# A change to a kernel

A Trainium2 kernel in Tile for eight cores. Each change is traced through the code before it is run; then its result is given, and at the end why.

## The inputs

From the reference program:

~~~python
kernel_name = 'mk_decoder_preln_d1_seqx_r8_d22f24'
~~~

The reference program's inputs, by name, type and shape, before any split over the cores:

~~~text
x: bfloat16 [16, 128, 256]
ctx_1024: bfloat16 [16, 128, 128]
fside_BxSx2_0: bfloat16 [16, 128, 2]
L0_attn_q_w: bfloat16 [256, 256]
L0_attn_q_b: bfloat16 [256]
L0_attn_k_w: bfloat16 [16, 256]
L0_attn_k_b: bfloat16 [16]
L0_attn_v_w: bfloat16 [16, 256]
L0_attn_v_b: bfloat16 [16]
L0_attn_o_w: bfloat16 [256, 256]
L0_attn_o_b: bfloat16 [256]
L0_xattn_Wq: bfloat16 [256, 256]
L0_xattn_Wkv: bfloat16 [128, 512]
L0_xattn_Wout: bfloat16 [256, 256]
L0_xattn_bout: bfloat16 [256]
L0_ffn_router_w: bfloat16 [16, 256]
L0_ffn_w_gate: bfloat16 [16, 256, 176]
L0_ffn_w_up: bfloat16 [16, 256, 176]
L0_ffn_w_down: bfloat16 [16, 176, 256]
L0_ffn_sh_gate: bfloat16 [256, 704]
L0_ffn_sh_up: bfloat16 [256, 704]
L0_ffn_sh_down: bfloat16 [704, 256]
L0_ffn_sh_gate_w: bfloat16 [256, 1]
~~~

## The kernel

This version passes the check below. Lines that stand in the diff are not repeated here, as marked.

~~~python
import numpy as np
import ml_dtypes
import concourse.bass as bass
from concourse import mybir
BF = mybir.dt.bfloat16
F32 = mybir.dt.float32
I32 = mybir.dt.int32
# ... lines 8 to 17 stand in the diff
    return {
        "x": (R8, None, None),
        "ctx_1024": (R8, None, None),
        "fside_BxSx2_0": (R8, None, None),
# ... lines 22 to 47 stand in the diff
        tc.tile_pool(name="psA", bufs=2, space=bass.MemoryType.PSUM) as psA,
        tc.tile_pool(name="psB", bufs=4, space=bass.MemoryType.PSUM) as psB,
    ):
        def load(eng, shape, src, name, dt=BF):
            t = cp.tile(shape, dt, name=name)
            eng.dma_start(out=t[:], in_=src)
            return t
# ... lines 55 to 366 stand in the diff
            cT = wp.tile([17, 256], BF, name="cT", tag="cT")
            nc.vector.tensor_copy(cT[:], cps[:].rearrange("p b t -> p (b t)"))
            cbp = pst("cbp", (P, 2, 256))
            nc.tensor.matmul(cbp[:, 0, :], sel, cT[:], start=True, stop=True)
# ... lines 371 to 404 stand in the diff
        nc.vector.scalar_tensor_tensor(ok2[:], fl, D_HI, ok1[:], OP.is_le, OP.mult)
        okr = wp.tile([P, 1], BF, name="okr")
        with nc.allow_low_precision("0/1 flags"):
            nc.vector.tensor_reduce(okr[:], ok2[:], axis=AX.X, op=OP.min)
        onec = wp.tile([P, 1], BF, name="onec")
        nc.vector.memset(onec[:], 1.0)
        cnt = pst("cnt", (1, 1))
        nc.tensor.matmul(cnt[:], okr[:], onec[:], start=True, stop=True)
        cnti = cp.tile([1, 1], I32, name="cnti")
# ... lines 414 to 420 stand in the diff
                every[:].rearrange("p r b h -> p r (b h)"), mine[:].rearrange("p b h -> p (b h)"),
                remote_sem=recv, repeat="R p f -> S p R f")
            cc.wait_inc(recv, inc, acquire=[every[:]])
        nc.sync.dma_start(out=out.rearrange("(r b) t h -> t r b h", b=2), in_=every[:])
~~~

## The check

Each version is built for the chip and then run in the instruction-level simulator with its race detector on. The run must end, and the outputs must be finite and agree with the reference within bounds. A version can fail by a data race, a semaphore race, a deadlock, NaN or inf, wrong values, a read of memory that it has not written, or a refusal by the build. The simulator fills memory that was never written with NaN and refuses most reads of bytes that still belong to an earlier tile. Tile gives a tile its slot at its first write; tiles of one tag take their slots in the order in which the code first writes them, while other ready work may be reordered; a deadlock over slots is found when the kernel is built.

## Change 1, to the kernel above

~~~diff
--- before.py
+++ after.py
@@ -8,10 +8,11 @@
 ACT = mybir.ActivationFunctionType
 OP = mybir.AluOpType
 AX = mybir.AxisListType
+ET = mybir.EngineType
 R8 = ("core_a", "core_b", "hbm")
 P = 128
 EPS = 1e-5
-NEG = -30000.0
+NEG = -1e30
 D_LO, D_HI = 1e-25, 1e25
 TWO_PI = 6.283185
 def input_shard_spec():
@@ -22,26 +23,20 @@
     }
 def _consts():
     p = np.arange(P)
-    c = np.zeros((P, 1024), np.float32)
+    c = np.zeros((P, 528), np.float32)
     c[:, 0:128] = np.eye(P)
     c[:, 128:256] = np.where(p[:, None] > p[None, :], NEG, 0.0)
-    c[:, 256:384] = np.where(p[None, :] > p[:, None], NEG, 0.0)
-    c[:16, 384:512] = (p[None, :] // 8) == np.arange(16)[:, None]
-    c[16, 512:640] = 1.0
-    c[:, 640:896] = 1.0
-    f = np.zeros((P, 16), np.float32)
+    c[:16, 256:384] = (p[None, :] // 8) == np.arange(16)[:, None]
+    c[16, 384:512] = 1.0
     for h in range(2):
-        f[:, h] = (p // 16) % 2 == h
+        c[:, 512 + h] = (p // 16) % 2 == h
     for h in range(4):
-        f[:, 2 + h] = (p // 8) % 4 == h
-    f[:, 6] = -0.5
-    return c.astype(ml_dtypes.bfloat16), f
+        c[:, 514 + h] = (p // 8) % 4 == h
+    return c.astype(ml_dtypes.bfloat16)
 def kernel(tc, ins, outs):
     nc = tc.nc
     out = outs[0]
-    cb, cf = _consts()
-    cb_d = nc.inline_tensor(cb, name="kc_bf")
-    cf_d = nc.inline_tensor(cf, name="kc_f32")
+    cb_d = nc.inline_tensor(_consts(), name="kc_bf")
     with (
         tc.tile_pool(name="const", bufs=1) as cp,
         tc.tile_pool(name="work", bufs=1) as wp,
@@ -55,312 +50,328 @@
         def dram(name, off, ap):
             return bass.AP(ins[name], off, ap)
         x_sb = load(nc.sync, [P, 2, 256], ins["x"].rearrange("b t h -> t b h"), "x_sb")
-        cbt = load(nc.scalar, [P, 1024], cb_d[:, :], "cbt")
-        cft = load(nc.scalar, [P, 16], cf_d[:, :], "cft", F32)
-        pos = load(nc.scalar, [P, 2, 2], ins["fside_BxSx2_0"].rearrange("b t p -> t b p"), "pos")
+        cbt = load(nc.scalar, [P, 528], cb_d[:, :], "cbt")
         qw = load(nc.sync, [P, 2, 256], ins["L0_attn_q_w"].rearrange("(m p) i -> p m i", p=P), "qw")
-        kwr = cp.tile([P, 256], BF, name="kwr")
-        for i in range(8):
-            (nc.sync if i % 2 else nc.scalar).dma_start(out=kwr[16 * i:16 * i + 16, :], in_=ins["L0_attn_k_w"][:, :])
-        vw = load(nc.sync, [16, 256], ins["L0_attn_v_w"][:, :], "vw")
-        bias = cp.tile([1, 1024], BF, name="bias")
-        nc.scalar.dma_start(out=bias[:, 0:256], in_=ins["L0_attn_q_b"][:].unsqueeze(0))
-        nc.scalar.dma_start(out=bias[:, 256:272], in_=ins["L0_attn_v_b"][:].unsqueeze(0))
-        nc.scalar.dma_start(out=bias[:, 512:768], in_=ins["L0_attn_o_b"][:].unsqueeze(0))
-        nc.scalar.dma_start(out=bias[:, 768:1024], in_=ins["L0_xattn_bout"][:].unsqueeze(0))
-        kb = load(nc.scalar, [1, 16], ins["L0_attn_k_b"][:].unsqueeze(0), "kb")
+        kwr = load(nc.scalar, [P, 256], dram("L0_attn_k_w", 0, [[0, 8], [256, 16], [1, 256]]), "kwr")
+        pos = load(nc.sync, [P, 2, 2], ins["fside_BxSx2_0"].rearrange("b t p -> t b p"), "pos")
+        vw = load(nc.scalar, [16, 256], ins["L0_attn_v_w"][:, :], "vw")
+        qb = load(nc.scalar, [P, 2], dram("L0_attn_q_b", 0, [[1, P], [P, 2]]), "qb")
+        kb = load(nc.gpsimd, [P, 1], dram("L0_attn_k_b", 0, [[0, 8], [1, 16], [1, 1]]), "kb")
+        vb = load(nc.gpsimd, [P, 16], dram("L0_attn_v_b", 0, [[0, P], [1, 16]]), "vb")
         ctx = load(nc.sync, [P, 2, 128], ins["ctx_1024"].rearrange("b t h -> t b h"), "ctx")
-        wkv = load(nc.sync, [P, 512], ins["L0_xattn_Wkv"][:, :], "wkv")
+        wkv = load(nc.scalar, [P, 512], ins["L0_xattn_Wkv"][:, :], "wkv")
         ow = load(nc.sync, [P, 2, 256], ins["L0_attn_o_w"].rearrange("(m p) i -> p m i", p=P), "ow")
         wq = load(nc.sync, [P, 2, 256], ins["L0_xattn_Wq"].rearrange("(k p) o -> p k o", p=P), "wq")
+        ob = load(nc.gpsimd, [P, 256], dram("L0_attn_o_b", 0, [[0, P], [1, 256]]), "ob")
+        bo = load(nc.gpsimd, [P, 256], dram("L0_xattn_bout", 0, [[0, P], [1, 256]]), "bo")
+        rw = load(nc.gpsimd, [16, 256], ins["L0_ffn_router_w"][:, :], "rw")
+        sgw = load(nc.gpsimd, [P, 2], ins["L0_ffn_sh_gate_w"].rearrange("(k p) o -> p (k o)", k=2), "sgw")
         wo = load(nc.sync, [P, 2, 256], ins["L0_xattn_Wout"].rearrange("(k p) o -> p k o", p=P), "wo")
-        rw = load(nc.sync, [16, 256], ins["L0_ffn_router_w"][:, :], "rw")
-        sgw = load(nc.sync, [P, 2], ins["L0_ffn_sh_gate_w"].rearrange("(k p) o -> p (k o)", k=2), "sgw")
+        shg = load(nc.sync, [P, 2, 704], ins["L0_ffn_sh_gate"].rearrange("(k p) i -> p k i", k=2), "shg")
+        shu = load(nc.sync, [P, 2, 704], ins["L0_ffn_sh_up"].rearrange("(k p) i -> p k i", k=2), "shu")
         wg = cp.tile([P, 2, 16, 176], BF, name="wg")
         wu = cp.tile([P, 2, 16, 176], BF, name="wu")
-        for k in range(2):
-            for t, n in ((wg, "L0_ffn_w_gate"), (wu, "L0_ffn_w_up")):
+        for t, n in ((wg, "L0_ffn_w_gate"), (wu, "L0_ffn_w_up")):
+            for k in range(2):
                 nc.sync.dma_start(out=t[:, k], in_=ins[n][:, k * P:(k + 1) * P, :].rearrange("e p i -> p e i"))
-        shg = load(nc.sync, [P, 2, 704], ins["L0_ffn_sh_gate"].rearrange("(k p) i -> p k i", k=2), "shg")
-        shu = load(nc.sync, [P, 2, 704], ins["L0_ffn_sh_up"].rearrange("(k p) i -> p k i", k=2), "shu")
         wd = cp.tile([P, 28, 256], BF, name="wd")
+        nc.sync.dma_start(out=wd[:, 22:27, :], in_=ins["L0_ffn_sh_down"][0:640].rearrange("(t p) h -> p t h", p=P))
+        nc.sync.dma_start(out=wd[64:128, 27, :], in_=ins["L0_ffn_sh_down"][640:704])
         nc.sync.dma_start(out=wd[:, 0:22, :], in_=dram("L0_ffn_w_down", 0, [[22 * 256, P], [256, 22], [1, 256]]))
-        nc.sync.dma_start(out=wd[:, 22:27, :], in_=ins["L0_ffn_sh_down"][0:640].rearrange("(t p) h -> p t h", p=P))
-        nc.vector.memset(wd[0:64, 27, :], 0.0)
-        nc.sync.dma_start(out=wd[64:128, 27, :], in_=ins["L0_ffn_sh_down"][640:704])
         ident = cbt[:, 0:128]
         maskT = cbt[:, 128:256]
-        mask = cbt[:, 256:384]
-        sel = cbt[0:17, 384:512]
-        sel2 = cbt[0:17, 512:640]
-        ones = cbt[0:1, 640:896]
-        bd2 = cft[:, 0:2]
-        bd4 = cft[:, 2:6]
-        mhalf = cft[:, 6:7]
+        sel = cbt[0:17, 256:384]
+        sel2 = cbt[0:17, 384:512]
         def pst(name, shape=(P, 512), dt=F32, tag="mm"):
             return psB.tile(list(shape), dt, name=name, tag=tag)
-        def transpose_to(dst, blocks, eng):
-            n = len(blocks)
-            ps = pst("tp", (P, n, P), BF)
+        def transposes(blocks):
+            ps = pst("tp", (P, len(blocks), P), BF)
             for i, b in enumerate(blocks):
                 r = b.shape[0]
                 nc.tensor.transpose(ps[:, i, 0:r], b, ident[0:r, 0:r])
-            r = blocks[0].shape[0]
-            src = ps[:, :, 0:r]
-            if eng is nc.scalar:
-                nc.scalar.copy(dst, src)
-            else:
-                eng.tensor_copy(dst, src)
-        ang = wp.tile([P, 2, 2, 2, 2], F32, name="ang")
-        for cs in range(2):
-            for hf in range(2):
-                f = (10000.0 ** (-hf / 2.0)) / (2 * np.pi)
-                nc.vector.tensor_scalar(ang[:, :, cs, :, hf], pos[:], float(f), 0.25 if cs == 0 else 0.0, OP.mult, OP.add)
-        angf = ang[:].rearrange("p a b c d -> p (a b c d)")
-        ki = wp.tile([P, 16], I32, name="ki")
-        nc.vector.tensor_copy(ki[:], angf)
-        kf = wp.tile([P, 16], F32, name="kf")
-        nc.vector.tensor_copy(kf[:], ki[:])
-        nc.vector.tensor_sub(kf[:], angf, kf[:])
-        cs4 = wp.tile([P, 2, 2, 4], BF, name="cs4")
-        nc.scalar.activation(cs4[:].rearrange("p a b c -> p (a b c)"), kf[:], ACT.Sin, scale=TWO_PI)
-        nc.scalar.preload_act_table_set("natural_log_exp_and_others")
-        csx = wp.tile([P, 4, 16, 4, 2], BF, name="csx")
-        for i in range(4):
-            nc.gpsimd.tensor_copy(
-                csx[:, i], cs4[:, i // 2, i % 2].unsqueeze(1).unsqueeze(3).broadcast_to([P, 16, 4, 2])
-            )
-        csT = cp.tile([P, 2, 2, 128], BF, name="csT")
-        ps = pst("tpc", (P, 2, 2, P), BF)
-        for b in range(2):
-            for cs in range(2):
-                nc.tensor.transpose(ps[:, cs, b, :], csx[:, b * 2 + cs].rearrange("p a b c -> p (a b c)"), ident)
-        nc.vector.tensor_copy(csT[:], ps[:])
-        cosT = csT[:, 0].rearrange("p b t -> p (b t)")
-        sinT = csT[:, 1].rearrange("p b t -> p (b t)")
+            return ps
+        bdf = cp.tile([P, 6], F32, name="bdf")
+        kbf = cp.tile([P, 1], F32, name="kbf")
+        mhalf = cp.tile([P, 1], F32, name="mhalf")
+        qbf = cp.tile([P, 2], F32, name="qbf")
         qwT = cp.tile([P, 2, 256], BF, name="qwT")
-        transpose_to(qwT[:].rearrange("p k (m o) -> p (k m) o", m=2), [qw[:, m, k * P:(k + 1) * P] for k in range(2) for m in range(2)], nc.vector)
         kwT = cp.tile([P, 2, 128], BF, name="kwT")
-        transpose_to(kwT[:], [kwr[:, k * P:(k + 1) * P] for k in range(2)], nc.vector)
         vwT = cp.tile([P, 2, 16], BF, name="vwT")
-        transpose_to(vwT[:], [vw[:, k * P:(k + 1) * P] for k in range(2)], nc.vector)
         owT = cp.tile([P, 2, 256], BF, name="owT")
-        transpose_to(owT[:].rearrange("p k (m o) -> p (k m) o", m=2), [ow[:, m, k * P:(k + 1) * P] for k in range(2) for m in range(2)], nc.vector)
         rw17 = cp.tile([P, 2, 17], BF, name="rw17")
-        rwv = rw[:].rearrange("e (k p) -> e k p", k=2)
-        transpose_to(rw17[:, :, 0:16], [rwv[:, k, :] for k in range(2)], nc.vector)
-        nc.vector.tensor_copy(rw17[:, :, 16], sgw[:])
-        kbr = cp.tile([1, 8, 16], BF, name="kbr")
-        nc.gpsimd.tensor_copy(kbr[:], kb[:].unsqueeze(1).broadcast_to([1, 8, 16]))
-        def rot(dst, src, n):
+        wqr = cp.tile([P, 2, 256], BF, name="wqr")
+        wkr = cp.tile([P, 256], BF, name="wkr")
+        csT = cp.tile([P, 2, 2, P], BF, name="csT")
+        ctxT = cp.tile([P, 2, P], BF, name="ctxT")
+        kBD4 = cp.tile([P, 4, 2, 256], BF, name="kBD4")
+        va1 = cp.tile([P, 2, 17], BF, name="va1")
+        va2 = cp.tile([P, 2, 32, 9], BF, name="va2")
+        xo = cp.tile([P, 2, 256], F32, name="xo")
+        flag = cp.tile([P, 2, 48], F32, name="flag")
+        mine = cp.tile([P, 2, 256], BF, name="mine")
+        every = cp.tile([P, 8, 2, 256], BF, name="every")
+        e20 = cp.tile([P, 2, 20], F32, name="e20")
+        bd2 = bdf[:, 0:2]
+        bd4 = bdf[:, 2:6]
+        def rot(dst, src):
             s = src.rearrange("p (n two) -> p n two", two=2)
             d = dst.rearrange("p (n two) -> p n two", two=2)
             nc.gpsimd.tensor_scalar_mul(d[:, :, 0], s[:, :, 1], -1.0)
             nc.gpsimd.tensor_copy(d[:, :, 1], s[:, :, 0])
-        wqr = cp.tile([P, 2, 256], BF, name="wqr")
-        rot(wqr[:].rearrange("p k o -> p (k o)"), wq[:].rearrange("p k o -> p (k o)"), 256)
-        wkr = cp.tile([P, 256], BF, name="wkr")
-        rot(wkr[:], wkv[:, 0:256], 128)
-        ctxT = cp.tile([P, 2, 128], BF, name="ctxT")
-        transpose_to(ctxT[:], [ctx[:, b, :] for b in range(2)], nc.vector)
-        ctxTf = ctxT[:].rearrange("p b t -> p (b t)")
-        def rope(dst, w_of, wr_of, nk, rhs_of, tag):
-            a = pst("ra", (P, 2, 256))
-            r = pst("rb", (P, 2, 256))
-            for t, w in ((a, w_of), (r, wr_of)):
-                for m in range(2):
-                    for k in range(nk):
-                        nc.tensor.matmul(t[:, m, :], w(k, m), rhs_of(k), start=(k == 0), stop=(k == nk - 1))
-            t1 = wp.tile([P, 2, 256], BF, name="t1" + tag)
-            t2 = wp.tile([P, 2, 256], BF, name="t2" + tag)
-            nc.vector.tensor_mul(t1[:], a[:], cosT.unsqueeze(1).broadcast_to([P, 2, 256]))
-            nc.vector.tensor_mul(t2[:], r[:], sinT.unsqueeze(1).broadcast_to([P, 2, 256]))
-            nc.vector.tensor_add(dst, t1[:], t2[:])
-        kr = wp.tile([P, 2, 256], BF, name="kr")
-        rope(kr[:], lambda k, m: wkv[:, m * P:(m + 1) * P], lambda k, m: wkr[:, m * P:(m + 1) * P], 1, lambda k: ctxTf, "k")
-        kBD4 = cp.tile([P, 4, 2, 256], BF, name="kBD4")
-        for h in range(4):
-            nc.vector.tensor_scalar_mul(kBD4[:, h], kr[:], bd4[:, h:h + 1])
-        va2 = cp.tile([P, 2, 32, 9], BF, name="va2")
-        nc.gpsimd.memset(va2[:, :, :, 8:9], 1.0)
-        for b in range(2):
-            ps = pst("v2", (P, 256))
-            nc.tensor.matmul(ps[:], ctxT[:, b, :], wkv[:, 256:512], start=True, stop=True)
-            nc.vector.tensor_copy(va2[:, b, :, 0:8], ps[:].rearrange("p (h d) -> p h d", d=8))
-        flag_parts = cp.tile([P, 2, 48], F32, name="flag_parts")
+        def prep():
+            nc.vector.tensor_copy(bdf[:], cbt[:, 512:518])
+            nc.vector.tensor_copy(kbf[:], kb[:])
+            nc.vector.tensor_copy(qbf[:], qb[:])
+            nc.gpsimd.memset(mhalf[:], -0.5)
+            nc.gpsimd.memset(va1[:, :, 16:17], 1.0)
+            nc.gpsimd.memset(va2[:, :, :, 8:9], 1.0)
+            nc.gpsimd.memset(wd[0:64, 27, :], 0.0)
+            nc.gpsimd.memset(e20[:, :, 16:20], 0.0)
+            ps = transposes([qw[:, m, k * P:(k + 1) * P] for k in range(2) for m in range(2)])
+            nc.scalar.copy(qwT[:].rearrange("p k (m o) -> p (k m) o", m=2), ps[:])
+            ps = transposes([kwr[:, k * P:(k + 1) * P] for k in range(2)] + [vw[:, k * P:(k + 1) * P] for k in range(2)])
+            nc.scalar.copy(kwT[:], ps[:, 0:2, :])
+            nc.scalar.copy(vwT[:], ps[:, 2:4, 0:16])
+            yield
+            ang = wp.tile([P, 2, 2, 2, 2], F32, name="ang")
+            for cs in range(2):
+                for hf in range(2):
+                    f = (10000.0 ** (-hf / 2.0)) / (2 * np.pi)
+                    nc.vector.tensor_scalar(ang[:, :, cs, :, hf], pos[:], float(f), 0.25 if cs == 0 else 0.0, OP.mult, OP.add)
+            angf = ang[:].rearrange("p a b c d -> p (a b c d)")
+            ki = wp.tile([P, 16], I32, name="ki")
+            nc.vector.tensor_copy(ki[:], angf)
+            kf = wp.tile([P, 16], F32, name="kf")
+            nc.vector.tensor_copy(kf[:], ki[:])
+            nc.vector.tensor_sub(kf[:], angf, kf[:])
+            cs4 = wp.tile([P, 2, 2, 4], BF, name="cs4")
+            nc.scalar.activation(cs4[:].rearrange("p a b c -> p (a b c)"), kf[:], ACT.Sin, scale=TWO_PI)
+            nc.scalar.preload_act_table_set("natural_log_exp_and_others")
+            csx = wp.tile([P, 4, 16, 4, 2], BF, name="csx")
+            for i in range(4):
+                nc.gpsimd.tensor_copy(csx[:, i], cs4[:, i // 2, i % 2].unsqueeze(1).unsqueeze(3).broadcast_to([P, 16, 4, 2]))
+            yield
+            ps = transposes([ow[:, m, k * P:(k + 1) * P] for k in range(2) for m in range(2)])
+            nc.scalar.copy(owT[:].rearrange("p k (m o) -> p (k m) o", m=2), ps[:])
+            ps = transposes([ctx[:, b, :] for b in range(2)])
+            nc.scalar.copy(ctxT[:], ps[:])
+            rot(wkr[:], wkv[:, 0:256])
+            for b in range(2):
+                nc.gpsimd.tensor_add(xo[:, b], x_sb[:, b], ob[:])
+            rot(wqr[:].rearrange("p k o -> p (k o)"), wq[:].rearrange("p k o -> p (k o)"))
+            yield
+            ps = pst("tpc", (P, 2, 2, P), BF)
+            for b in range(2):
+                for cs in range(2):
+                    nc.tensor.transpose(ps[:, cs, b, :], csx[:, b * 2 + cs].rearrange("p a b c -> p (a b c)"), ident)
+            nc.vector.tensor_copy(csT[:], ps[:])
+            yield
+            ctxTf = ctxT[:].rearrange("p b t -> p (b t)")
+            kr = wp.tile([P, 2, 256], BF, name="kr")
+            for m in range(2):
+                ps = pst("kr", (P, 2, 256))
+                nc.tensor.matmul(ps[:, 0, :], wkv[:, m * P:(m + 1) * P], ctxTf, start=True, stop=True)
+                nc.tensor.matmul(ps[:, 1, :], wkr[:, m * P:(m + 1) * P], ctxTf, start=True, stop=True)
+                t = wp.tile([P, 2, 256], BF, name="tk", tag="tk", bufs=2)
+                nc.vector.tensor_mul(t[:], ps[:], csT[:].rearrange("p c b t -> p c (b t)"))
+                nc.gpsimd.tensor_add(kr[:, m], t[:, 0], t[:, 1])
+                for h in range(4):
+                    nc.gpsimd.tensor_scalar_mul(kBD4[:, h, m], kr[:, m], bd4[:, h:h + 1])
+                yield
+            for b in range(2):
+                ps = pst("v2", (P, 256))
+                nc.tensor.matmul(ps[:], ctxT[:, b, :], wkv[:, 256:512], start=True, stop=True)
+                nc.scalar.copy(va2[:, b, :, 0:8], ps[:].rearrange("p (h d) -> p h d", d=8))
+            yield
+            rwv = rw[:].rearrange("e (k p) -> e k p", k=2)
+            ps = transposes([rwv[:, k, :] for k in range(2)])
+            nc.scalar.copy(rw17[:, :, 0:16], ps[:, :, 0:16])
+            nc.gpsimd.tensor_copy(rw17[:, :, 16], sgw[:])
+            yield
         def layernorm(dst, src, b):
-            st = wp.tile([P, 6], F32, name="st", tag="st", bufs=4)
+            st = wp.tile([P, 6], F32, name="st", tag=f"st{b}", bufs=2)
             nc.vector.bn_stats(st[:], src)
-            mv = wp.tile([P, 2], F32, name="mv", tag="mv", bufs=4)
+            mv = wp.tile([P, 2], F32, name="mv", tag=f"mv{b}", bufs=2)
             nc.vector.bn_aggr(mv[:], st[:])
-            rs = wp.tile([P, 2], F32, name="rs", tag="rs", bufs=4)
+            rs = wp.tile([P, 2], F32, name="rs", tag=f"rs{b}", bufs=2)
             nc.vector.tensor_scalar_add(rs[:, 0:1], mv[:, 1:2], EPS)
-            nc.gpsimd.tensor_tensor(rs[:, 1:2], rs[:, 0:1], mhalf, OP.pow)
+            nc.gpsimd.tensor_tensor(rs[:, 1:2], rs[:, 0:1], mhalf[:], OP.pow)
             nc.vector.tensor_scalar(dst, src, mv[:, 0:1], rs[:, 1:2], OP.subtract, OP.mult)
-        def softmax_exact(pT, q_of, kfull, nh, scale, masked, strip_heads):
-            for h in range(nh):
-                lhs, rhs, dst = q_of(h), kfull(h), strip_heads(h)
-                ps = pst("xs", (P, P))
-                if masked:
-                    nc.tensor.matmul(ps[:], ident, mask, start=True, stop=False)
-                nc.tensor.matmul(ps[:], lhs, rhs, start=not masked, stop=True)
-                mx = wp.tile([P, 1], F32, name="mx", tag="mx", bufs=2)
-                nc.vector.reduce_max(mx[:], ps[:], axis=AX.X)
-                nc.vector.tensor_scalar_mul(mx[:], mx[:], -scale)
-                pr = wp.tile([P, P], BF, name="pr", tag="pr", bufs=2)
-                nc.scalar.activation(pr[:], ps[:], ACT.Exp, bias=mx[:, 0:1], scale=scale)
-                pt = pst("xt", (P, P), BF)
-                nc.tensor.transpose(pt[:], pr[:], ident)
-                nc.vector.tensor_copy(dst, pt[:])
-        def run(exact):
-            xT = wp.tile([P, 2, 256], BF, name="xT", tag="xT", bufs=2)
-            for b in range(2):
-                xn = wp.tile([P, 256], BF, name="xn", tag="xn", bufs=2)
-                layernorm(xn[:], x_sb[:, b, :], b)
-                transpose_to(xT[:, :, b * P:(b + 1) * P], [xn[:, k * P:(k + 1) * P] for k in range(2)], nc.vector)
-            qps = pst("qps", (P, 2, 256))
+        def softmax_exact(lhs, rhs, dst, scale, masked):
+            ps = pst("xs", (P, P))
+            if masked:
+                nc.tensor.matmul(ps[:], maskT, ident, start=True, stop=False)
+            nc.tensor.matmul(ps[:], lhs, rhs, start=not masked, stop=True)
+            mx = wp.tile([P, 1], F32, name="mx", tag="mx", bufs=2)
+            nc.vector.reduce_max(mx[:], ps[:], axis=AX.X)
+            nc.vector.tensor_scalar_mul(mx[:], mx[:], -scale)
+            pr = wp.tile([P, P], BF, name="pr", tag="pr", bufs=2)
+            nc.scalar.activation(pr[:], ps[:], ACT.Exp, bias=mx[:, 0:1], scale=scale)
+            pt = pst("xt", (P, P), BF)
+            nc.tensor.transpose(pt[:], pr[:], ident)
+            nc.vector.tensor_copy(dst, pt[:])
+        sc8 = float(1.0 / np.sqrt(np.float32(8)))
+        def batch(b, exact, st):
+            def wt(shape, dt, name, **kw):
+                return wp.tile(shape, dt, name=f"{name}{b}", tag=f"{name}{b}", **kw)
+            def normed_T(src, dst):
+                xn = wt([P, 256], BF, "xn")
+                layernorm(xn[:], src, b)
+                yield
+                ps = transposes([xn[:, k * P:(k + 1) * P] for k in range(2)])
+                nc.vector.tensor_copy(dst, ps[:])
+            xT = wt([P, 2, P], BF, "xT")
+            yield from normed_T(x_sb[:, b, :], xT[:])
+            yield
+            qps = pst("qps", (P, 2, P))
             for m in range(2):
                 for k in range(2):
-                    nc.tensor.matmul(qps[:, m, :], qwT[:, k, m * P:(m + 1) * P], xT[:, k, :], start=(k == 0), stop=False)
-                nc.tensor.matmul(qps[:, m, :], bias[:, m * P:(m + 1) * P], ones, start=False, stop=True)
-            qT = wp.tile([P, 2, 256], BF, name="qT", tag="qT")
-            nc.scalar.copy(qT[:], qps[:])
-            kps = pst("kps", (P, 256))
+                    nc.tensor.matmul(qps[:, m, :], qwT[:, k, m * P:(m + 1) * P], xT[:, k, :], start=(k == 0), stop=(k == 1))
+            kps = pst("kps", (P, P + 16))
             for k in range(2):
-                nc.tensor.matmul(kps[:], kwT[:, k, :], xT[:, k, :], start=(k == 0), stop=False)
-            nc.tensor.matmul(kps[:], kbr[:].rearrange("p a b -> p (a b)"), ones, start=False, stop=True)
-            kBD2 = wp.tile([P, 2, 256], BF, name="kBD2", tag="kBD2")
+                nc.tensor.matmul(kps[:, 0:P], kwT[:, k, :], xT[:, k, :], start=(k == 0), stop=(k == 1))
+            for k in range(2):
+                nc.tensor.matmul(kps[:, P:P + 16], xT[:, k, :], vwT[:, k, :], start=(k == 0), stop=(k == 1))
+            qT = wt([P, 2, P], BF, "qT")
+            kBD2 = wt([P, 2, P], BF, "kBD2")
+            for m in range(2):
+                nc.scalar.activation(qT[:, m], qps[:, m], ACT.Identity, bias=qbf[:, m:m + 1])
             for h in range(2):
-                nc.vector.tensor_scalar_mul(kBD2[:, h], kps[:], bd2[:, h:h + 1])
-            va1 = wp.tile([P, 2, 17], BF, name="va1", tag="va1")
-            nc.gpsimd.memset(va1[:, :, 16:17], 1.0)
-            vps = pst("vps", (P, 2, 16))
-            for b in range(2):
-                for k in range(2):
-                    nc.tensor.matmul(vps[:, b, :], xT[:, k, b * P:(b + 1) * P], vwT[:, k, :], start=(k == 0), stop=False)
-                nc.tensor.matmul(vps[:, b, :], ones[:, 0:P], bias[:, 256:272], start=False, stop=True)
-            nc.vector.tensor_copy(va1[:, :, 0:16], vps[:])
-            x1 = wp.tile([P, 2, 256], F32, name="x1", tag="x1")
-            x2T = wp.tile([P, 2, 256], BF, name="x2T", tag="x2T")
-            for b in range(2):
-                tk = slice(b * P, (b + 1) * P)
-                pT = wp.tile([P, 4, 2, 2, P], BF, name="pT1", tag="pT1", bufs=2)
+                nc.vector.tensor_scalar(kBD2[:, h], kps[:, 0:P], kbf[:, 0:1], bd2[:, h:h + 1], OP.add, OP.mult)
+            nc.vector.tensor_add(va1[:, b, 0:16], kps[:, P:P + 16], vb[:])
+            yield
+            pT = wt([P, 4, 2, 2, P], BF, "pTa")
+            av = None
+            for sp in range(2):
                 if exact:
-                    def q_of(h):
-                        return qT[32 * ((h % 8) // 2):32 * ((h % 8) // 2) + 32, h // 8, tk]
-                    def k_of(h):
-                        return kBD2[32 * ((h % 8) // 2):32 * ((h % 8) // 2) + 32, h % 2, tk]
-                    softmax_exact(pT, q_of, k_of, 16, 0.25, True, lambda h: pT[:, (h % 8) // 2, h % 2, h // 8, :])
+                    for i in range(2):
+                        s = sp * 2 + i
+                        for h in range(2):
+                            for m in range(2):
+                                softmax_exact(qT[32 * s:32 * s + 32, m, :], kBD2[32 * s:32 * s + 32, h, :], pT[:, s, h, m, :], 0.25, True)
                 else:
-                    for sp in range(2):
+                    sc = psA.tile([P, 2, 512], F32, name="sc", tag="sc")
+                    for i in range(2):
+                        nc.tensor.matmul(sc[:, i, :], ident, maskT.unsqueeze(1).broadcast_to([P, 4, P]), start=True, stop=False)
+                    for h in range(2):
+                        for i in range(2):
+                            r = slice(32 * (sp * 2 + i), 32 * (sp * 2 + i) + 32)
+                            nc.tensor.matmul(sc[:, i, h * 256:(h + 1) * 256], kBD2[r, h, :], qT[r, :, :], start=False, stop=(h == 1))
+                    nc.scalar.activation(pT[:, sp * 2:sp * 2 + 2].rearrange("p s h m q -> p s (h m q)"), sc[:], ACT.Exp, scale=0.25)
+                yield
+            av = pst("av", (P, 16, 17))
+            for sp in range(2):
+                for s in (sp * 2, sp * 2 + 1):
+                    for h in range(2):
+                        for m in range(2):
+                            nc.tensor.matmul(av[:, 8 * m + 2 * s + h, :], pT[:, s, h, m, :], va1[:, b, :], start=True, stop=True)
+                if sp == 0:
+                    yield
+            rd = wt([P, 48], F32, "rdx")[:] if exact else flag[:, b]
+            nc.vector.reciprocal(rd[:, 0:16], av[:, :, 16])
+            ao = wt([P, 256], BF, "ao")
+            nc.vector.tensor_mul(ao[:].rearrange("p (h d) -> p h d", d=16), av[:, :, 0:16], rd[:, 0:16].unsqueeze(2).broadcast_to([P, 16, 16]))
+            yield
+            aoT = wt([P, 2, P], BF, "aoT")
+            ps = transposes([ao[:, k * P:(k + 1) * P] for k in range(2)])
+            nc.vector.tensor_copy(aoT[:], ps[:])
+            pj = pst("pj", (P, 256))
+            for k in range(2):
+                nc.tensor.matmul(pj[:], aoT[:, k, :], owT[:, k, :], start=(k == 0), stop=(k == 1))
+            x1 = wt([P, 256], F32, "x1")
+            nc.vector.tensor_add(x1[:], pj[:], xo[:, b])
+            x1b = wt([P, 256], F32, "x1b")
+            nc.gpsimd.tensor_add(x1b[:], x1[:], bo[:])
+            yield
+            xT2 = wt([P, 2, P], BF, "xT2")
+            yield from normed_T(x1[:], xT2[:])
+            yield
+            qr = wt([P, 2, P], BF, "qr")
+            for m in range(2):
+                ps = pst("qr", (P, 2, P))
+                for c, w in enumerate((wq, wqr)):
+                    for k in range(2):
+                        nc.tensor.matmul(ps[:, c, :], w[:, k, m * P:(m + 1) * P], xT2[:, k, :], start=(k == 0), stop=(k == 1))
+                t = wt([P, 2, P], BF, "tq", bufs=2)
+                nc.vector.tensor_mul(t[:], ps[:], csT[:, :, b, :])
+                nc.vector.tensor_add(qr[:, m], t[:, 0], t[:, 1])
+                yield
+            tk = slice(b * P, (b + 1) * P)
+            pT = wt([P, 2, 4, 4, P], BF, "pTx")
+            for m in range(2):
+                for sp in range(2):
+                    if exact:
+                        for s in (sp * 2, sp * 2 + 1):
+                            for h in range(4):
+                                r = slice(32 * s, 32 * s + 32)
+                                softmax_exact(qr[r, m, :], kBD4[r, h, m, tk], pT[:, m, s, h, :], sc8, False)
+                    else:
                         sc = psA.tile([P, 2, 512], F32, name="sc", tag="sc")
-                        for i in range(2):
-                            nc.tensor.matmul(sc[:, i, :], ident, maskT.unsqueeze(1).broadcast_to([P, 4, P]), start=True, stop=False)
-                        for h in range(2):
+                        for h in range(4):
                             for i in range(2):
-                                s = sp * 2 + i
-                                r = slice(32 * s, 32 * s + 32)
-                                nc.tensor.matmul(sc[:, i, h * 256:(h + 1) * 256], kBD2[r, h, tk], qT[r, :, tk], start=False, stop=(h == 1))
-                        nc.scalar.activation(pT[:, sp * 2:sp * 2 + 2].rearrange("p s h m q -> p s (h m q)"), sc[:], ACT.Exp, scale=0.25)
-                av = pst("av", (P, 16, 17))
-                for m in range(2):
-                    for s in range(4):
-                        for h in range(2):
-                            nc.tensor.matmul(av[:, 8 * m + 2 * s + h, :], pT[:, s, h, m, :], va1[:, b, :], start=True, stop=True)
-                if not exact:
-                    nc.vector.tensor_copy(flag_parts[:, b, 0:16], av[:, :, 16])
-                rd = wp.tile([P, 16], F32, name="rd", tag="rd", bufs=2)
-                nc.vector.reciprocal(rd[:], av[:, :, 16])
-                ao = wp.tile([P, 256], BF, name="ao", tag="ao", bufs=2)
-                nc.vector.tensor_mul(ao[:].rearrange("p (h d) -> p h d", d=16), av[:, :, 0:16], rd[:].unsqueeze(2).broadcast_to([P, 16, 16]))
-                aoT = wp.tile([P, 2, P], BF, name="aoT", tag="aoT", bufs=2)
-                transpose_to(aoT[:], [ao[:, k * P:(k + 1) * P] for k in range(2)], nc.vector)
-                pj = pst("pj", (P, 256))
-                for k in range(2):
-                    nc.tensor.matmul(pj[:], aoT[:, k, :], owT[:, k, :], start=(k == 0), stop=False)
-                nc.tensor.matmul(pj[:], ones[:, 0:P], bias[:, 512:768], start=False, stop=True)
-                nc.vector.tensor_add(x1[:, b, :], pj[:], x_sb[:, b, :])
-                xn = wp.tile([P, 256], BF, name="xn2", tag="xn", bufs=2)
-                layernorm(xn[:], x1[:, b, :], b)
-                transpose_to(x2T[:, :, tk], [xn[:, k * P:(k + 1) * P] for k in range(2)], nc.vector)
-            qr = wp.tile([P, 2, 256], BF, name="qr", tag="qr")
-            rope(qr[:], lambda k, m: wq[:, k, m * P:(m + 1) * P], lambda k, m: wqr[:, k, m * P:(m + 1) * P], 2, lambda k: x2T[:, k, :], "q")
-            x2 = wp.tile([P, 2, 256], F32, name="x2", tag="x2")
-            hT = wp.tile([P, 2, 256], BF, name="hT", tag="hT")
-            sc8 = float(1.0 / np.sqrt(np.float32(8)))
-            for b in range(2):
-                tk = slice(b * P, (b + 1) * P)
-                pT = wp.tile([P, 2, 4, 4, P], BF, name="pT2", tag="pT2", bufs=2)
-                if exact:
-                    def q_of(h):
-                        g = (h % 16) // 4
-                        return qr[32 * g:32 * g + 32, h // 16, tk]
-                    def k_of(h):
-                        g = (h % 16) // 4
-                        return kBD4[32 * g:32 * g + 32, h % 4, h // 16, tk]
-                    softmax_exact(pT, q_of, k_of, 32, sc8, False, lambda h: pT[:, h // 16, (h % 16) // 4, h % 4, :])
-                else:
-                    for m in range(2):
-                        for sp in range(2):
-                            sc = psA.tile([P, 2, 512], F32, name="sc", tag="sc")
-                            for h in range(4):
-                                for i in range(2):
-                                    s = sp * 2 + i
-                                    r = slice(32 * s, 32 * s + 32)
-                                    nc.tensor.matmul(sc[:, i, h * P:(h + 1) * P], kBD4[r, h, m, tk], qr[r, m, tk], start=True, stop=True)
-                            nc.scalar.activation(pT[:, m, sp * 2:sp * 2 + 2].rearrange("p s h q -> p s (h q)"), sc[:], ACT.Exp, scale=sc8)
-                av = pst("av", (P, 32, 9))
-                for h in range(32):
-                    nc.tensor.matmul(av[:, h, :], pT[:, h // 16, (h % 16) // 4, h % 4, :], va2[:, b, h, :], start=True, stop=True)
-                if not exact:
-                    nc.vector.tensor_copy(flag_parts[:, b, 16:48], av[:, :, 8])
-                rd = wp.tile([P, 32], F32, name="rd2", tag="rd2", bufs=2)
-                nc.vector.reciprocal(rd[:], av[:, :, 8])
-                ao = wp.tile([P, 256], BF, name="ao", tag="ao", bufs=2)
-                nc.vector.tensor_mul(ao[:].rearrange("p (h d) -> p h d", d=8), av[:, :, 0:8], rd[:].unsqueeze(2).broadcast_to([P, 32, 8]))
-                aoT = wp.tile([P, 2, P], BF, name="aoT", tag="aoT", bufs=2)
-                transpose_to(aoT[:], [ao[:, k * P:(k + 1) * P] for k in range(2)], nc.vector)
-                pj = pst("pj", (P, 256))
-                for k in range(2):
-                    nc.tensor.matmul(pj[:], aoT[:, k, :], wo[:, k, :], start=(k == 0), stop=False)
-                nc.tensor.matmul(pj[:], ones[:, 0:P], bias[:, 768:1024], start=False, stop=True)
-                nc.vector.tensor_add(x2[:, b, :], pj[:], x1[:, b, :])
-                xn = wp.tile([P, 256], BF, name="xn3", tag="xn", bufs=2)
-                layernorm(xn[:], x2[:, b, :], b)
-                xv = xn[:].rearrange("t (k p) -> t k p", k=2)
-                transpose_to(hT[:, :, tk], [xv[:, k, :] for k in range(2)], nc.vector)
+                                r = slice(32 * (sp * 2 + i), 32 * (sp * 2 + i) + 32)
+                                nc.tensor.matmul(sc[:, i, h * P:(h + 1) * P], kBD4[r, h, m, tk], qr[r, m, :], start=True, stop=True)
+                        nc.scalar.activation(pT[:, m, sp * 2:sp * 2 + 2].rearrange("p s h q -> p s (h q)"), sc[:], ACT.Exp, scale=sc8)
+                    yield
+            av = pst("avx", (P, 32, 9))
+            for m in range(2):
+                for sp in range(2):
+                    for s in (sp * 2, sp * 2 + 1):
+                        for h in range(4):
+                            hh = 16 * m + 4 * s + h
+                            nc.tensor.matmul(av[:, hh, :], pT[:, m, s, h, :], va2[:, b, hh, :], start=True, stop=True)
+                    if (m, sp) != (1, 1):
+                        yield
+            nc.vector.reciprocal(rd[:, 16:48], av[:, :, 8])
+            ao = wt([P, 256], BF, "ao")
+            nc.vector.tensor_mul(ao[:].rearrange("p (h d) -> p h d", d=8), av[:, :, 0:8], rd[:, 16:48].unsqueeze(2).broadcast_to([P, 32, 8]))
+            yield
+            aoT = wt([P, 2, P], BF, "aoT")
+            ps = transposes([ao[:, k * P:(k + 1) * P] for k in range(2)])
+            nc.vector.tensor_copy(aoT[:], ps[:])
+            pj = pst("pj", (P, 256))
+            for k in range(2):
+                nc.tensor.matmul(pj[:], aoT[:, k, :], wo[:, k, :], start=(k == 0), stop=(k == 1))
+            x2 = x2p[b]
+            nc.vector.tensor_add(x2[:], pj[:], x1b[:])
+            yield
+            yield from normed_T(x2[:], st["hT"][:, :, tk])
+            yield
+        def router(st):
+            hT = st["hT"]
             lg = pst("lg", (P, 2, 17))
             for b in range(2):
                 for k in range(2):
                     nc.tensor.matmul(lg[:, b, :], hT[:, k, b * P:(b + 1) * P], rw17[:, k, :], start=(k == 0), stop=(k == 1))
             nmx = wp.tile([P, 2], F32, name="nmx", tag="nmx")
             nc.vector.tensor_reduce(nmx[:], lg[:, :, 0:16], axis=AX.X, op=OP.max, negate=True)
-            e20 = wp.tile([P, 2, 20], F32, name="e20", tag="e20")
-            nc.vector.memset(e20[:, :, 16:20], 0.0)
             zz = wp.tile([P, 2], F32, name="zz", tag="zz")
-            for b in range(2):
-                nc.scalar.activation(e20[:, b, 0:16], lg[:, b, 0:16], ACT.Exp, bias=nmx[:, b:b + 1], accum_out=zz[:, b:b + 1])
             sg = wp.tile([P, 2], F32, name="sg", tag="sg")
             nc.scalar.activation(sg[:], lg[:, :, 16], ACT.Exp, scale=-1.0)
+            for b in range(2):
+                nc.scalar.activation(e20[:, b, 0:16], lg[:, b, 0:16], ACT.Exp, bias=nmx[:, b:b + 1], accum_out=zz[:, b:b + 1])
+            yield
             t8 = wp.tile([P, 2, 8], F32, name="t8", tag="t8")
             rep = wp.tile([P, 2, 20], F32, name="rep", tag="rep")
+            den = wp.tile([P, 2, 2], F32, name="den", tag="den")
             for b in range(2):
                 nc.vector.max(t8[:, b, :], e20[:, b, 0:16])
+            nc.vector.tensor_scalar_add(den[:, 1, :], sg[:], 1.0)
             nc.vector.memset(t8[:, :, 4:8], 0.0)
             for b in range(2):
                 nc.vector.match_replace(rep[:, b, :], t8[:, b, :], e20[:, b, :], 0.0)
+            yield
             se = wp.tile([P, 2, 16], F32, name="se", tag="se")
             nc.vector.tensor_sub(se[:], e20[:, :, 0:16], rep[:, :, 0:16])
-            den = wp.tile([P, 2, 2], F32, name="den", tag="den")
             s4 = wp.tile([P, 2], F32, name="s4", tag="s4")
             nc.vector.reduce_sum(s4[:], se[:], axis=AX.X)
             nc.vector.scalar_tensor_tensor(den[:, 0, :], zz[:], 1e-9, s4[:], OP.mult, OP.max)
-            nc.vector.tensor_scalar_add(den[:, 1, :], sg[:], 1.0)
             rde = wp.tile([P, 2, 2], F32, name="rde", tag="rde")
             nc.vector.reciprocal(rde[:], den[:])
             comb = wp.tile([P, 2, 17], BF, name="comb", tag="comb")
             nc.vector.tensor_mul(comb[:, :, 0:16], se[:], rde[:, 0, :].unsqueeze(2).broadcast_to([P, 2, 16]))
             nc.vector.tensor_copy(comb[:, :, 16], rde[:, 1, :])
+            yield
             cps = pst("cps", (17, 2, P), BF)
             for b in range(2):
                 nc.tensor.transpose(cps[:, b, :], comb[:, b, :], ident)
@@ -371,34 +382,70 @@
             nc.tensor.matmul(cbp[:, 1, :], sel2, cT[:], start=True, stop=True)
             cB = wp.tile([P, 2, 256], BF, name="cB", tag="cB")
             nc.vector.tensor_copy(cB[:], cbp[:])
-            def wcol(wr, ws, t, k):
-                if t < 22:
-                    return wr[:, k].rearrange("p e i -> p (e i)").rearrange("p (c t) -> p t c", t=22)[:, t, :]
-                o = (t - 22) * 128 if t < 27 else 576
-                return ws[:, k, o:o + 128]
-            ys = [pst("y", (P, 256)) for b in range(2)]
-            for j in range(14):
-                gu = psA.tile([P, 2, 512], F32, name="gu", tag="sc")
-                for a, (wr, ws) in enumerate(((wg, shg), (wu, shu))):
-                    for i in range(2):
-                        for k in range(2):
-                            nc.tensor.matmul(gu[:, a, i * 256:(i + 1) * 256], wcol(wr, ws, 2 * j + i, k), hT[:, k, :], start=(k == 0), stop=(k == 1))
-                s = wp.tile([P, 512], BF, name="s", tag="s", bufs=3)
-                nc.scalar.activation(s[:], gu[:, 0, :], ACT.Silu)
-                hp = wp.tile([P, 2, 256], BF, name="hp", tag="hp", bufs=14)
-                nc.vector.tensor_mul(hp[:].rearrange("p a t -> p (a t)"), s[:], gu[:, 1, :])
-                hid = wp.tile([P, 2, 256], BF, name="hid", tag="hid", bufs=14)
-                nc.vector.tensor_mul(hid[:], hp[:], cB[:, 0 if j < 11 else 1, :].unsqueeze(1).broadcast_to([P, 2, 256]))
+            st["cB"] = cB
+            yield
+        def wcol(wr, ws, t, k):
+            if t < 22:
+                return wr[:, k].rearrange("p e i -> p (e i)").rearrange("p (c t) -> p t c", t=22)[:, t, :]
+            o = (t - 22) * 128 if t < 27 else 576
+            return ws[:, k, o:o + 128]
+        ORDER = [11, 12, 13] + list(range(11))
+        def gate_up(st, j):
+            gu = psA.tile([P, 2, 512], F32, name="gu", tag="sc")
+            for a, (wr, ws) in enumerate(((wg, shg), (wu, shu))):
                 for i in range(2):
-                    t = 2 * j + i
-                    for b in range(2):
-                        nc.tensor.matmul(ys[b][:], hid[:, i, b * P:(b + 1) * P], wd[:, t, :], start=(t == 0), stop=(t == 27))
-            for b in range(2):
-                nc.vector.tensor_add(mine[:, b, :], ys[b][:], x2[:, b, :])
-        mine = cp.tile([P, 2, 256], BF, name="mine")
-        every = cp.tile([P, 8, 2, 256], BF, name="every")
-        run(False)
-        fl = flag_parts[:].rearrange("p a b -> p (a b)")
+                    for k in range(2):
+                        nc.tensor.matmul(gu[:, a, i * 256:(i + 1) * 256], wcol(wr, ws, 2 * j + i, k), st["hT"][:, k, :], start=(k == 0), stop=(k == 1))
+            s = wp.tile([P, 512], BF, name="s", tag="s", bufs=3)
+            nc.scalar.activation(s[:], gu[:, 0, :], ACT.Silu)
+            hp = wp.tile([P, 2, 256], BF, name="hp", tag="hp", bufs=14)
+            nc.vector.tensor_mul(hp[:].rearrange("p a t -> p (a t)"), s[:], gu[:, 1, :])
+            st["hp"][j] = hp
+        def weigh(st, j):
+            nc.vector.tensor_mul(st["hid"][j][:], st["hp"][j][:], st["cB"][:, 0 if j < 11 else 1, :].unsqueeze(1).broadcast_to([P, 2, 256]))
+        def down(st, y, b, j, first, last):
+            for i in range(2):
+                nc.tensor.matmul(y[:], st["hid"][j][:, i, b * P:(b + 1) * P], wd[:, 2 * j + i, :], start=(first and i == 0), stop=(last and i == 1))
+        hid = [cp.tile([P, 2, 256], BF, name=f"hid{j}") for j in range(14)]
+        x2p = [cp.tile([P, 256], F32, name=f"x2p{b}") for b in range(2)]
+        def new_state():
+            return {"hp": {}, "hid": hid, "hT": wp.tile([P, 2, 256], BF, name="hT", tag="hT")}
+        def ffn(st, lag_gen):
+            y = pst("y", (P, 256))
+            done = 0
+            for n, j in enumerate(ORDER):
+                gate_up(st, j)
+                if n >= 1:
+                    next(lag_gen, None)
+                if n >= 4:
+                    while done < n - 1:
+                        weigh(st, ORDER[done])
+                        down(st, y, 0, ORDER[done], done == 0, False)
+                        done += 1
+            while done < 14:
+                weigh(st, ORDER[done])
+                down(st, y, 0, ORDER[done], False, done == 13)
+                done += 1
+            nc.vector.tensor_add(mine[:, 0, :], y[:], x2p[0][:])
+        st = new_state()
+        with tc.manual_schedule(engines={ET.PE, ET.Activation, ET.DVE}):
+            gens = {"p": prep(), "a": batch(0, False, st), "b": batch(1, False, st)}
+            order = (
+                "pa" "b" "p" "a" "b" "a" "aa" "p" "b" "p" "b" "aa" "b" "p" "a" "bb" "a" "p" "ap" "b" "aa" "b" "a" "p" "b" "a" "b" "p"
+            )
+            for c in order:
+                next(gens[c], None)
+            fin = {"a": False, "b": False}
+            order2 = "a" "b" "aa" "bb" "aa" "b" "a" "b" "a" "b" "a" "b" "a" "b" "a" "b" "a" "b" "b" "b" "b" "b" "b" "b" "b"
+            for c in order2:
+                next(gens[c], None)
+            for g in gens.values():
+                for _ in g:
+                    pass
+            r = router(st)
+            next(r)
+            ffn(st, r)
+        fl = flag[:].rearrange("p a b -> p (a b)")
         ok1 = wp.tile([P, 96], F32, name="ok1")
         nc.vector.tensor_scalar(ok1[:], fl, D_LO, None, OP.is_ge)
         ok2 = wp.tile([P, 96], F32, name="ok2")
@@ -414,7 +461,18 @@
         nc.vector.tensor_copy(cnti[:], cnt[:])
         rv = nc.values_load(cnti[0:1, 0:1], min_val=0, max_val=128)
         with tc.If(rv < 128, preferred_fallthrough_block=False):
-            run(True)
+            s2 = new_state()
+            for b in range(2):
+                for _ in batch(b, True, s2):
+                    pass
+            r = router(s2)
+            for _ in r:
+                pass
+            ffn(s2, iter(()))
+        y1 = pst("y1", (P, 256))
+        for n, j in enumerate(ORDER):
+            down(st, y1, 1, j, n == 0, n == 13)
+        nc.vector.tensor_add(mine[:, 1, :], y1[:], x2p[1][:])
         with tc.collective(replica_groups=[list(range(8))], shared_outs=[every[:]], sems=1) as cc:
             (recv,) = cc.sems
             inc = cc.remote_dma_broadcast_einops(
~~~

### Trace

1. The diff in order.
- Constants: `NEG` becomes -1e30, and one bf16 table of 528 columns replaces two.
- Loads: biases arrive spread over partitions, and `kwr` and `kb` through a step-0 AP.
- `prep()` and `batch()` become generators. Persistent tiles (`va1`, `va2`, `xo`, `flag`, `e20`, `hid0..13`, `x2p0/1`) move to `cp`.
- Bias matmuls are replaced by elementwise adds.
- The router and FFN are split, with `y` for batch 0 held through the FFN.
- Segments are issued in an explicit order under `manual_schedule`.
- The batch 1 down-projection moves after the `If`.

2. Constant indices. `ident` is 0:128 and `maskT` 128:256. `sel` is 256:384, with rows 0..15 filled and row 16 zero. `sel2` is 384:512, where only row 16 is ones. `bdf` copies 512:518, which is columns 512, 513 and 514..517. The old `mask` is gone: does `matmul(ps, maskT, ident)` reproduce it? It computes maskT.T @ ident, so out[q,k] is NEG where k > q. That is the causal mask.

3. Does -1e30 make NaN? Products are 0 or -1e30, both finite, and fp32 holds -1e30. Exp sees about -2.5e29 and falls to its low saturation value. The diagonal is never masked, so in the exact path the row maximum is a real score.

4. Biases. `qb[p,m]` is element p+128m, matching row p of `qps[:, m]`. `kb` repeats 16 values 8 times, and (k+kb)*bd2 equals the old result. `vb` repeats along partitions, matching tokens in `kps[:, P:P+16]`. `xo` = x+ob and `x1b` = x1+bo. Each old bias matmul has its replacement. Stop flags moved to `k == 1`, so every group still closes.

5. DMA shapes. `kwr` is a [128,256] destination fed by [8,16,256]. The element counts agree, and row 16i+j gets weight row j. Whether the builder takes unequal dimension counts is not printed. The leading 8 limits the engines used, a cost in speed only. `kb` is the same form with 128 elements. This stays a small open risk.

6. Engine legality. GpSimd touches only SBUF, among it `t`, `kr`, `kBD4`, `xo`, `x1b`, `wqr`, `wkr`, `csx`, `rw17`, `rs`. PSUM reads are on `nc.vector` or `nc.scalar`. The two pointer scalars in the `kBD2` op are both F32, which matters because the Trainium skill's VectorE page says two [P,1] scalars must share a dtype. No VectorE op takes two PSUM tensors. `va1` and `ao` use one PSUM input each.

7. Is every producer traced before its consumer? Number the segments.
- prep: p1 qwT/kwT/vwT and bias casts, p2 csx, p3 owT/ctxT/wkr/xo/wqr, p4 csT, p5 and p6 `kBD4` for m=0 and m=1, p7 `va2`, p8 `rw17`.
- batch: 1 norm, 2 xT, 3 q/k/v, 4-5 scores, 6-7 av, 8 projection, 9-10 norm, 11-12 qr, 13-16 cross scores, 17-20 avx, 21 x2, 22-23 norm into hT.

8. `order` expands to p1 a1 b1 p2 a2 b2 a3 a4 a5 p3 b3 p4 b4 a6 a7 b5 p5 a8 b6 b7 a9 p6 a10 p7 b8 a11 a12 b9 a13 p8 b10 a14 b11 p9. Segment a3 follows p1, a8 follows p3, a11 follows p4, a13 follows p5. For b: b3 after p1, b8 after p3, b11 after p4. `order2` gives a15 b12 a16 a17 b13 b14 a18 a19 b15 a20 b16 a21 b17 a22 b18 a23 b19 and so on. a15 needs p6 and a17 needs p7, and both are earlier. The final loop drains the generators before `router`, which needs p8 and both halves of `hT`. No read comes before its write.

9. Slots of `psB` (4, one bank each). Can a held accumulator starve a later tile? `av` of a spans a6-a7 with nothing between, and b6-b7 likewise. a17-a20 holds `avx`. Between come b13, b14, b15, using only `psA`. b17-b20 holds another, with a22 and a23 between: one transpose tile. In the FFN, `lg`, `y`, `cps` and `cbp` are at most four together, and `lg` is read out before `y` is first written at n=4. After the `If`, `y1` meets no live tile. No cycle forms.

10. `psA` has 2 slots of two banks. Each `sc` or `gu` is written and consumed inside one segment, so instructions earlier in issue order release it. Total PSUM is 4+4 banks.

11. Accumulation. In `kps` the K group closes before the V group's start clears the bank's bits. The Trainium skill's PSUM page says clearing bits leaves data, so K survives. `y` owns its bank, with start only at done=0. Scores keep one row group per bank plus the mask matmul, and cross scores never accumulate.

12. FFN lag. `next(r)` runs logits. n=1 gives `match_replace`, n=2 `comb`, n=3 `cB`. The first `weigh` is at n=4, so `st["cB"]` exists. At n=4 done goes 0..2, at n=13 it reaches 12, and the tail does 12 and 13 with the stop on 13. All 14 `hid` tiles are written. `hp` has 14 buffers, and the exact pass reuses them after their readers.

13. After the `If`, `down(st, y1, 1, ...)` reads `hid`, and the last add reads `x2p[1]`. Both states share these tiles, so either path leaves full contents. `mine[:, 0]` comes from `ffn` and `mine[:, 1]` after. The broadcast follows both.

14. `flag` now holds reciprocals: columns 0:16 and 16:48 for both b, all 96 written. The bounds 1e-25 and 1e25 are symmetric under inversion, so the test means the same. The exact path writes `rdx`, not `flag`. `e20[:, :, 16:20]` and the ones columns of `va1` and `va2` are set in p1 and never overwritten.

15. Space: `hid` adds 14336 bytes a partition, while the two large weight tables remain 22528 together. The enumerated tiles are far below the 208 KiB usable.

16. Weighing: the riskiest access is the interleaved use of `psB` with `avx` held over several yields. The order strings close it, since at most one foreign tile intervenes. The step-0 `kwr` load is the remaining doubt and shows no fault in printed lines. The forecast is a pass.

Verdict before the run: it passes the check (chance of passing: 77 in 100).

### Result

The version passed the check.

## Why change 1 passed

A near version deadlocked:

~~~text
concourse.bass_interp.DeadlockException: Deadlock detected!
Tile x21_2281 (needed by I-2282, InstTensorTensor from kernel.py::333) is waiting for a slot of tag 'x21' (without tag= or offset=, a tile's tag is its name) of pool 'work' (bufs=1); all of that tag's slots are held by x21_687.
If the tiles on a line above must be live at the same time, raise bufs= for their tag or give some of them another tag.
Core 0, ins I-2285, InstBNStats from kernel.py::191 deadlocked waiting for instruction I-2282, InstTensorTensor from kernel.py::333 to complete in instruction I-2285
[cut]
~~~

From that version to this one (the hunks that bear on the fault; 3 others are left out):

~~~diff
--- before.py
+++ after.py
@@ -330,7 +333,6 @@
             for k in range(2):
                 nc.tensor.matmul(pj[:], aoT[:, k, :], wo[:, k, :], start=(k == 0), stop=(k == 1))
-            x2 = wt([P, 256], F32, "x2")
+            x2 = x2p[b]
             nc.vector.tensor_add(x2[:], pj[:], x1b[:])
-            st["x2"][b] = x2
             yield
             yield from normed_T(x2[:], st["hT"][:, :, tk])
@@ -406,7 +408,7 @@
                 nc.tensor.matmul(y[:], st["hid"][j][:, i, b * P:(b + 1) * P], wd[:, 2 * j + i, :], start=(first and i == 0), stop=(last and i == 1))
         hid = [cp.tile([P, 2, 256], BF, name=f"hid{j}") for j in range(14)]
-        x2p = [None, None]
+        x2p = [cp.tile([P, 256], F32, name=f"x2p{b}") for b in range(2)]
         def new_state():
-            return {"x2": [None, None], "hp": {}, "hid": hid, "hT": wp.tile([P, 2, 256], BF, name="hT", tag="hT")}
+            return {"hp": {}, "hid": hid, "hT": wp.tile([P, 2, 256], BF, name="hT", tag="hT")}
         def ffn(st, lag_gen):
             y = pst("y", (P, 256))
@@ -425,5 +427,5 @@
                 down(st, y, 0, ORDER[done], False, done == 13)
                 done += 1
-            nc.vector.tensor_add(mine[:, 0, :], y[:], st["x2"][0][:])
+            nc.vector.tensor_add(mine[:, 0, :], y[:], x2p[0][:])
         st = new_state()
         with tc.manual_schedule(engines={ET.PE, ET.Activation, ET.DVE}):
@@ -459,5 +461,4 @@
         nc.vector.tensor_copy(cnti[:], cnt[:])
         rv = nc.values_load(cnti[0:1, 0:1], min_val=0, max_val=128)
-        x2l = st["x2"][1]
         with tc.If(rv < 128, preferred_fallthrough_block=False):
             s2 = new_state()
@@ -469,9 +470,8 @@
                 pass
             ffn(s2, iter(()))
-            nc.vector.tensor_copy(x2l[:], s2["x2"][1][:])
         y1 = pst("y1", (P, 256))
         for n, j in enumerate(ORDER):
             down(st, y1, 1, j, n == 0, n == 13)
-        nc.vector.tensor_add(mine[:, 1, :], y1[:], x2l[:])
+        nc.vector.tensor_add(mine[:, 1, :], y1[:], x2p[1][:])
         with tc.collective(replica_groups=[list(range(8))], shared_outs=[every[:]], sems=1) as cc:
             (recv,) = cc.sems
~~~

The place that could most easily have broken is the batch 1 residual, which must live from the first pass, across `tc.If`, to the last add into `mine[:, 1, :]`. `batch(1, ...)` is traced twice, once before the `If` and once inside it, so a tile that both passes make through `wt` is asked for twice under one tag.

In the near version that residual was `x2 = wt([P, 256], F32, "x2")`, tag `x21` for b=1, in pool `work` with `bufs=1`. The first copy was still needed after the second was requested: `x2l = st["x2"][1]` is written by `nc.vector.tensor_copy(x2l[:], s2["x2"][1][:])` and read by the last add. The message says this: x21_2281 waits for a slot of tag `x21`, held by x21_687. That release comes only after work behind the waiting write.

Here `x2p = [cp.tile([P, 256], F32, name=f"x2p{b}") for b in range(2)]` makes each tile once. `x2 = x2p[b]` has the exact pass overwrite the same bytes, so no second slot is asked for. `hid` is shared in the same way, so `down(st, y1, 1, ...)` reads whichever pass wrote last.

On a chip. No chip run of this version is shown, and a pass in the simulator leaves that open.

The trace in hindsight. The forecast was right. Step 13 decided it: "both states share these tiles" names the fact that matters, though only as a question of contents. Steps 9 and 10 looked for slot cycles only in PSUM, so the `work` tags requested again by the exact pass were not examined, apart from `hp` in step 12.

False: step 15, "`hid` adds 14336 bytes a partition": the old `hid` tag in `work` already had `bufs=14` tiles of the same size, so these bytes move to `cp` and the total does not grow by them. The 22528 for `wg` and `wu` is right, at 2·16·176·2 = 11264 bytes each, but the step leaves out `wd` at 28·256·2 = 14336. Also false: step 1, which lists `va2` and `flag` among tiles that move to `cp`; the removed lines show `va2` and `flag_parts` already made by `cp.tile`.

The pass settles step 5's doubt about the step-0 loads for the build and simulator.

To carry over. When a pass is traced a second time inside an `If` and a result of the first pass is read after it, check each tile that outlives the first pass: under a one-buffer tag a second tile waits for a slot the first still holds, while one persistent tile written by both passes does not.
